# A change to a kernel

A Trainium2 kernel in raw Bass. Each change is traced through the code before it is run; then its result is given, and at the end why.

## The inputs

From the reference program:

~~~python
kernel_name = 'mk_cond_resid_d2_seqx_r4_488e15'
~~~

The reference program's inputs, by name, type and shape:

~~~text
x: float32 [4, 512, 256]
cond_1024: float32 [4, 256]
L0_cond_base_up: float32 [256, 256]
L0_cond_base_down: float32 [256, 256]
L0_cond_ln_gamma: float32 [256]
L0_cond_ln_beta: float32 [256]
L0_cond_W1: float32 [256, 256]
L0_cond_bias1: float32 [256]
L0_cond_W2: float32 [256, 8192]
L0_cond_bias2: float32 [8192]
L1_cond_Wx: float32 [256, 256]
L1_cond_Wh: float32 [256, 256]
L1_cond_b: float32 [256]
~~~

## The kernel

This version passes the check below. Parts that the changes do not touch are left out, as marked.

~~~python
from contextlib import ExitStack
import concourse.bass as bass
from concourse import mybir
F32 = mybir.dt.float32
BF16 = mybir.dt.bfloat16
ALU = mybir.AluOpType
ACT = mybir.ActivationFunctionType
AX = mybir.AxisListType
P = 128
RANK = 8
LN_EPS = 1e-5
TS = 16
PAIR = 2 * TS
NPART = 3
def adaptive_lowrank_then_recurrence(nc, x, cond, base_up, base_down, ln_gamma, ln_beta, W1, bias1, W2,
                                     bias2, Wx, Wh, b_rnn, out):
    B, T, D = x.shape
    K2 = D // P
    NTYPE = 4
    A1, B1, A2, B2 = range(NTYPE)
    Q = B * RANK
# ... lines 22 to 32 stand in the diff
    assert B * PAIR == P
    assert Q == 32 and K2 == 2 and D == 256 and T == 512 and NCH == 4
    with ExitStack() as ctx:
        def sb(name, shape, dt=F32):
            return ctx.enter_context(nc.sbuf_tensor(name, shape, dt))
        def sem(name):
            return ctx.enter_context(nc.semaphore(name))
        bank = [ctx.enter_context(nc.psum_tensor(f"bank{i}", [P, 512], F32)) for i in range(8)]
        cond_sb = sb("cond_sb", [B, D])
        gamma_sb = sb("gamma_sb", [B, D])
# ... lines 43 to 49 stand in the diff
        down_sb = sb("down_sb", [P, K2, D])
        wx_sb = sb("wx_sb", [P, K2, D])
        wh_sb = sb("wh_sb", [P, K2, D])
        b_rows = sb("b_rows", [NPART, D])
        zeros = sb("zeros", [P, P])
        ident = sb("ident", [P, P])
# ... lines 56 to 62 stand in the diff
        std = sb("std", [B, 1])
        rstd = sb("rstd", [B, 1])
        cn = sb("cn", [B, D])
        eps_sb = sb("eps_sb", [B, 1])
        cT = sb("cT", [P, K2, B])
# ... lines 68 to 79 stand in the diff
        xT = sb("xT", [P, K2, B, T])
        u_sb = sb("u_sb", [P, B, P])
        v_sb = sb("v_sb", [Q, 2, B, HQ])
        mid0 = sb("mid0", [P, K2, B, P])
        mid_fill = sb("mid_fill", [P, K2, P])
        x2T = sb("x2T", [P, K2, T * B])
        whp = [sb(f"whp{i}", [P, K2, D], BF16) for i in range(NPART)]
        wxp = [sb(f"wxp{i}", [P, K2, D], BF16) for i in range(NPART)]
        wres = sb("wres", [P, 2, K2, D])
        b_part = sb("b_part", [NPART, 2, D], BF16)
        b_res = sb("b_res", [NPART, 2, D])
        b3 = sb("b3", [NPART, NPART, D])
        b3h = sb("b3h", [P, D], BF16)
        xp = [sb(f"xp{i}", [P, K2, TC], BF16) for i in range(NPART)]
        x_res = sb("x_res", [P, K2, TC])
        h_ring = w2_sb[:, :, A2:].rearrange("p k j n -> p k (j n)")[:, :, 0:RING * W].rearrange(
# ... lines 96 to 99 left out
        y_sb = sb("y_sb", [P, K2, B, PAIR])
        o_sb = sb("o_sb", [P, D])
# ... lines 102 to 104 left out
        ld_cond = sem("ld_cond")
        ld_gb = sem("ld_gb")
        ld_w1 = sem("ld_w1")
        ld_bias2 = sem("ld_bias2")
# ... lines 109 to 119 stand in the diff
        std_ready = sem("std_ready")
        cn_ready = sem("cn_ready")
        condT_ready = sem("condT_ready")
# ... lines 123 to 127 left out
        tr_ready = sem("tr_ready")
        tr_moved = sem("tr_moved")
        upT_psum = sem("upT_psum")
# ... lines 131 to 136 stand in the diff
        b1T_ready = sem("b1T_ready")
        u_psum = sem("u_psum")
        u_ready = sem("u_ready")
        v_psum = sem("v_psum")
        v_ready = sem("v_ready")
        mid_psum = sem("mid_psum")
        mid_ready = sem("mid_ready")
        up_psum = sem("up_psum")
        x2_first = sem("x2_first")
        x2_rest = sem("x2_rest")
        a2m_ready = sem("a2m_ready")
        b1m_ready = sem("b1m_ready")
        low_psum = sem("low_psum")
        low_moved = sem("low_moved")
        rows_psum = sem("rows_psum")
        rows_moved = sem("rows_moved")
        fmid_psum = sem("fmid_psum")
        fmid_ready = sem("fmid_ready")
        fup_psum = sem("fup_psum")
        x2_fill = sem("x2_fill")
# ... lines 157 to 168 left out
        y_ready = sem("y_ready")
        yT_ready = sem("yT_ready")
        o_ready = sem("o_ready")
# ... lines 172 to 199 stand in the diff
            for pair in range(NPAIR):
                body(pair, pair == 0, pair == NPAIR - 1)
        @block.sync
        def _(sp):
            w2v = W2.rearrange("(k p) (j n) -> k p j n", p=P, j=NTYPE)
            def load_x(n):
# ... lines 206 to 215 stand in the diff
            sp.dma_start(wx_sb[:], Wx.rearrange("(k p) n -> p k n", p=P)).then_inc(ld_rnn, 16)
            sp.dma_start(wh_sb[:], Wh.rearrange("(k p) n -> p k n", p=P)).then_inc(ld_rnn, 16)
            load_w2(1)
            for n in range(1, NTT):
                load_x(n)
            def write_pair(done_pair):
                sp.wait_ge(o_ready, done_pair + 1)
                for b in range(B):
                    sp.dma_start(out[b, bass.ds(done_pair * PAIR, PAIR), :],
                                 o_sb[PAIR * b:PAIR * (b + 1), :]).then_inc(out_done, 16)
            def output(pair, first, last):
                if not first:
                    write_pair(pair - 1)
                if last:
                    write_pair(pair)
            over_pairs(output)
            sp.wait_ge(out_done, 16 * B * NPAIR)
        @block.gpsimd
        def _(pool):
            nc.gpsimd.memset(zeros[:], 0.0).then_inc(pool_step, 1)
            nc.gpsimd.memset(ones[:], 1.0).then_inc(const_ready, 1)
            nc.gpsimd.memset(b3h[:], 0.0).then_inc(pool_step, 1)
            nc.gpsimd.memset(eps_sb[:], LN_EPS).then_inc(const_ready, 1)
            pool.wait_ge(pool_step, 2)
            nc.gpsimd.affine_select(out=ident[:], in_=zeros[:], compare_op=ALU.not_equal, fill=1.0, base=0,
                                    pattern=[[-1, P]], channel_multiplier=1).then_inc(const_ready, 1)
            nc.gpsimd.affine_select(out=sel3[:].rearrange("p q r -> p (q r)"), in_=zeros[:],
                                    compare_op=ALU.not_equal, fill=1.0, base=0,
# ... lines 244 to 251 stand in the diff
                ins.then_inc(pool_step, 1)
                pool.wait_ge(pool_step, count[0])
            def parts(src, dst):
                then_wait(nc.gpsimd.tensor_copy(dst[0][:], src[:]))
                then_wait(nc.gpsimd.tensor_tensor(wres[:, 0], src[:], dst[0][:], ALU.subtract))
                then_wait(nc.gpsimd.tensor_copy(dst[1][:], wres[:, 0]))
                then_wait(nc.gpsimd.tensor_tensor(wres[:, 1], wres[:, 0], dst[1][:], ALU.subtract))
                return nc.gpsimd.tensor_copy(dst[2][:], wres[:, 1])
# ... lines 260 to 267 left out
            row = ident[0:NPART, 0:NPART]
            then_wait(nc.gpsimd.tensor_scalar(b3[:, 0], b_part[:, 0], row[:, 0:1], None, ALU.mult))
            then_wait(nc.gpsimd.tensor_scalar(b3[:, 1], b_part[:, 1], row[:, 1:2], None, ALU.mult))
            then_wait(nc.gpsimd.tensor_scalar(b3[:, 2], b_res[:, 1], row[:, 2:3], None, ALU.mult))
            then_wait(nc.gpsimd.tensor_tensor(b3[:, 0], b3[:, 0], b3[:, 1], ALU.add))
            nc.gpsimd.tensor_tensor(b3h[0:NPART], b3[:, 0], b3[:, 2], ALU.add).then_inc(bp_ready, 1)
            pool.wait_ge(ld_rnn, 32)
# ... lines 275 to 294 stand in the diff
            for m in range(K2):
                nc.scalar.copy(h_start[:, m, 0:B], bank[7][:, B * m:B * (m + 1)]).then_inc(h_ready, 1)
            for k in range(K2):
                act.wait_ge(tr_ready, k + 1)
                nc.scalar.copy(xT[:, k, :, 0:P], bank[6 - k][:].rearrange("p (b t) -> p b t", b=B)).then_inc(
                    tr_moved, 1)
            act.wait_ge(hpre_ready, 1)
            act.wait_ge(ld_w1, 32)
            for m in range(K2):
                nc.scalar.activation(gT[:, m, :], bank[7][:, 32 + B * m:32 + B * (m + 1)], ACT.Gelu,
# ... lines 305 to 316 stand in the diff
                nc.scalar.copy(xp[0][:], x2T[:, :, bass.ds(col0, TC)]).then_inc(xp1_ready, 1)
            def x_part2(tile_no):
                act.wait_ge(xr_ready, tile_no + 1)
                nc.scalar.copy(xp[1][:], x_res[:]).then_inc(xp2_ready, 1)
            act.wait_ge(x2_first, K2)
            x_part1(0)
            x_part2(0)
            def move_rows(done_pair):
                act.wait_ge(yT_ready, K2 * (done_pair + 1))
# ... lines 326 to 337 stand in the diff
                for s in range(PAIR):
                    tile, i = 2 * pair + s // TS, s % TS
                    for m in range(K2):
                        act.wait_ge(z_ready, 2 * PAIR * pair + 2 * s + m + 1)
                        zt = zbank(s // TS, s % 2, m)[:, B * (s % TS // 2):B * (s % TS // 2 + 1)]
                        nc.scalar.activation(h_ring[:, m, slot(pair, s), 0:B], zt, ACT.Tanh).then_inc(h_ready, 1)
                    if not (last and s >= TS):
                        if i == 0:
                            if tile + 1 in REST:
                                act.wait_ge(x2_rest, REST[tile + 1])
                            if (tile + 1) % (P // TS) == 0:
                                act.wait_ge(x2_fill, B * K2 * ((tile + 1) // (P // TS)))
                            if tile > 2:
                                act.wait_ge(y_ready, tile - 2)
                            x_part1((PAIR * pair + TS * (s // TS + 1)) * B)
                        if i == 1:
# ... lines 354 to 362 stand in the diff
            over_pairs(states)
        @block.vector
        def _(dve):
            steps = [0]
            def then_wait(ins):
                steps[0] += 1
                ins.then_inc(dve_step, 1)
# ... lines 370 to 375 left out
            then_wait(nc.vector.tensor_scalar(cn[:], cond_sb[:], mv[:, 0:1], rstd[:], ALU.subtract, ALU.mult))
            dve.wait_ge(ld_gb, 32)
            then_wait(nc.vector.tensor_tensor(cn[:], cn[:], gamma_sb[:], ALU.mult))
            nc.vector.tensor_tensor(cn[:], cn[:], beta_sb[:], ALU.add).then_inc(cn_ready, 1)
            dve.wait_ge(const_ready, 4)
            nc.vector.tensor_reduce(rmask[:], sel3[:].rearrange("p q r -> p r q"), AX.X, ALU.add)
            then_wait(nc.vector.tensor_reduce(bmask[:], sel3[:].rearrange("p (j b) r -> p b j r", b=B), AX.XY,
                                              ALU.add))
            dve.wait_ge(cT_psum, 1)
            nc.vector.tensor_copy(cT[:].rearrange("p k b -> p (k b)"),
# ... lines 386 to 421 stand in the diff
            def x_res1(tile_no, col0):
                dve.wait_ge(xp1_ready, tile_no + 1)
                nc.vector.tensor_tensor(x_res[:], x2T[:, :, bass.ds(col0, TC)], xp[0][:],
                                        ALU.subtract).then_inc(xr_ready, 1)
            def x_part3(tile_no):
                dve.wait_ge(xp2_ready, tile_no + 1)
                nc.vector.tensor_tensor(xp[2][:], x_res[:], xp[1][:], ALU.subtract).then_inc(xp3_ready, 1)
            dve.wait_ge(x2_first, K2)
            x_res1(0, 0)
            x_part3(0)
            def output_sum(p, col0, in_pair):
                if p == 0 and not (isinstance(in_pair, int) and in_pair == 0):
                    dve.wait_ge(yT_ready, K2 * in_pair)
                for k in range(K2):
                    last = nc.vector.tensor_tensor(
                        y_sb[:, k, :, TS * p:TS * (p + 1)],
                        x2T[:, k, bass.ds(col0, TC)].rearrange("p (t b) -> p b t", b=B),
# ... lines 439 to 474 stand in the diff
                    q = s % 2
                    tile, i = 2 * pair + s // TS, s % TS
                    for k in range(K2):
                        dve.wait_ge(h_ready, 2 * PAIR * pair + 2 * s + k + 1)
# ... lines 479 to 481 left out
                    for k in range(K2):
                        dve.wait_ge(r_ready, 2 * PAIR * pair + 2 * s + k + 1)
                        nc.vector.tensor_tensor(l_ring[:, k, q, 0:B], r_ring[:, k, q, 0:B], r_hi[:, k, q, 0:B],
                                                ALU.subtract).then_inc(l_ready, 1)
                    if not (last and s >= TS):
                        if i == 1:
                            x_res1(tile + 1, (PAIR * pair + TS * (s // TS + 1)) * B)
                        if i == 2:
                            x_part3(tile + 1)
                    if s == SUMS and not first:
                        output_sum(1, (PAIR * pair - TS) * B, pair - 1)
                    if s == TS + SUMS:
# ... lines 494 to 505 stand in the diff
            over_pairs(residues)
        @block.tensor
        def _(pe):
            zeros_h = zeros[:].bitcast(BF16)
            pe.wait_ge(pool_step, 1)
            for _ in range(WARM):
                nc.tensor.matmul(bank[0][:, 0:D], zeros_h[:, 0:P], zeros_h[:, 0:D], start=True, stop=True)
            pe.wait_ge(const_ready, 4)
            pe.wait_ge(ld_cond, 16)
            for k in range(K2):
# ... lines 516 to 524 stand in the diff
                for b in range(B):
                    last = nc.tensor.transpose(bank[6 - k][:, P * b:P * (b + 1)], x_sb[:, b, 0, P * k:P * (k + 1)],
                                               ident[:])
                last.then_inc(tr_ready, 1)
            def base_down_product(m, k):
                pe.wait_ge(tr_moved, k + 1)
                nc.tensor.matmul(columns(bank[4 + m][:]), down_sb[:, k, P * m:P * (m + 1)], xT[:, k, :, 0:P],
                                 start=(k == 0), stop=False, skip_group_check=True)
# ... lines 533 to 570 stand in the diff
                last = nc.tensor.transpose(bank[7][:, 16 + B * k:16 + B * (k + 1)], cn[:, P * k:P * (k + 1)],
                                           ident[0:B, 0:B])
            last.then_inc(cT_psum, 1)
            pe.wait_ge(ld_down, 16)
            base_down_product(0, 0)
            pe.wait_ge(ld_w1, 32)
            pe.wait_ge(cT_ready, 1)
            for m in range(K2):
                for k in range(K2):
# ... lines 580 to 628 stand in the diff
                if halves[0] == 0 and pairs[0] == (0, 0):
                    nc.tensor.matmul(zb, b3h[:, P * m:P * (m + 1)], ones[:], start=True, stop=False,
                                     skip_group_check=True)
                for k in halves:
                    for w, v in pairs:
# ... lines 634 to 639 stand in the diff
                    if not (isinstance(done_pair, int) and done_pair == 0):
# ... lines 641 to 688 stand in the diff
                last.then_inc(rows_psum, 1)
            def recurrence(pair, first, last):
                for s in range(PAIR):
                    p, q = s // TS, s % 2
                    tile, i = 2 * pair + p, s % TS
                    col0 = B * (s % TS // 2)
                    done = 2 * PAIR * pair + 2 * s
                    def product(part, k, m, rhs, stop=False):
                        n = B if stop else W
                        return nc.tensor.matmul(zbank(p, q, m)[:, col0:col0 + n], whp[part][:, k, P * m:P * (m + 1)],
                                                rhs[:, 0:n],
                                                start=False, stop=stop, skip_group_check=True)
                    for k in range(K2):
                        pe.wait_ge(h_ready, done + k + 1)
# ... lines 703 to 705 left out
                    pe.wait_ge(r_ready, done + 1)
# ... lines 707 to 709 left out
                    pe.wait_ge(r_ready, done + 2)
                    for part in range(2):
                        product(part, 1, 0, r_hi[:, 1, q, :])
                    pe.wait_ge(l_ready, done + 1)
                    product(0, 0, 0, l_ring[:, 0, q, :])
                    pe.wait_ge(l_ready, done + 2)
                    product(0, 1, 0, l_ring[:, 1, q, :], stop=True).then_inc(z_ready, 1)
                    for part in range(2):
                        product(part, 1, 1, r_hi[:, 1, q, :])
                    product(0, 0, 1, l_ring[:, 0, q, :])
# ... lines 720 to 745 stand in the diff
            pe.wait_ge(wxp_ready, 1)
            pe.wait_ge(bp_ready, 1)
            for arrived, pairs in ((xp1_ready, PAIRS6[0:3]), (xp2_ready, PAIRS6[3:5]), (xp3_ready, PAIRS6[5:6])):
                pe.wait_ge(arrived, 1)
                for q in range(2):
                    for m in range(K2):
                        input_products(0, q, m, range(K2), pairs)
# ... lines 753 to 773 left out
~~~

## The check

Each version is built for the chip and then run in the instruction-level simulator with its race detector on. The run must end, and the outputs must be finite and agree with the reference within bounds. A version can fail by a data race, a semaphore race, a deadlock, NaN or inf, wrong values, a read of memory that it has not written, or a refusal by the build. The simulator fills memory that was never written with NaN and refuses most reads of bytes that still belong to an earlier tile. The race detector takes semaphore waits and drains, with what follows from them, as order. Queue order serves between TensorE's matmuls and transposes, except in the row-tile case below; on another engine it does not order a compute instruction's write after an earlier compute instruction's read, whatever the distance. It also counts as data races, when nothing orders them, two engines on one PSUM bank and 32-partition quadrant, reads included; two matmuls from different row tiles of one tiling mode into one bank and quadrant; and two Pool instructions in which different Q7 cores both read or both write the same 16 partitions, the cores being counted from each operand's start partition. A wait on an engine's compute instruction covers its earlier compute instructions. Most reads of SBUF or PSUM bytes last written under another tensor's name are refused, padding included.

## Change 1, to the kernel above

~~~diff
--- before.py
+++ after.py
@@ -22,11 +22,13 @@
     WCOL = D * RANK
     CH = 512
     NCH = WCOL // CH
+    NPC = NCH // 2
     NTT = T // P
     NTILE = T // TS
     NPAIR = NTILE // 2
     RING = 2 * PAIR
     TC = TS * B
+    DC = CH // RANK
     W = 52
     HQ = P // 2
     WARM = 16
@@ -43,7 +45,7 @@
         beta_sb = sb("beta_sb", [B, D])
         w1_sb = sb("w1_sb", [P, K2, D])
         bias1_sb = sb("bias1_sb", [P, K2])
-        bias2_sb = sb("bias2_sb", [NTYPE, WCOL])
+        bias2_sb = sb("bias2_sb", [2 * NTYPE, NPC, CH])
         w2_sb = sb("w2_sb", [P, K2, NTYPE, WCOL])
         x_sb = sb("x_sb", [P, B, NTT, D])
         up_sb = sb("up_sb", [P, K2, D])
@@ -56,7 +58,7 @@
         sel3 = sb("sel3", [P, P // RANK, RANK])
         rmask = sb("rmask", [P, RANK])
         bmask = sb("bmask", [P, B])
-        quadrant = sb("quadrant", [NTYPE, NTYPE, Q])
+        quadrant = sb("quadrant", [2 * NTYPE, 2 * NTYPE, Q])
         ones = sb("ones", [P, TC // 2], BF16)
         stats = sb("stats", [B, 6])
         mv = sb("mv", [B, 2])
@@ -68,12 +70,11 @@
         gT = sb("gT", [P, K2, B])
         gRep = sb("gRep", [P, K2, B, RANK])
         wmul = sb("wmul", [P, 2, CH])
-        fac = sb("fac", [P, D])
+        fac = [sb(f"fac{h}", [P, NPC, 2, DC]) for h in range(2)]
         a2T = sb("a2T", [P, K2, Q])
         b1T = sb("b1T", [P, K2, Q])
-        facm = sb("facm", [P, B, D])
-        b1m = sb("b1m", [Q, B, D])
-        b2s = sb("b2s", [P, D])
+        a2m = sb("a2m", [P, B, D])
+        b1m = sb("b1m", [P, B, D])
         upT = sb("upT", [P, K2, D])
         wd = sb("wd", [P, B, K2, D])
         wu = sb("wu", [P, B, K2, D])
@@ -109,11 +110,12 @@
         ld_x = [sem(f"ld_x{n}") for n in range(NTT)]
         ld_down = sem("ld_down")
         ld_up = sem("ld_up")
-        ld_w2 = [[[sem(f"ld_w2_{h}_{c}_{k}") for k in range(K2)] for c in range(NCH)] for h in range(2)]
+        ld_w2 = [[[sem(f"ld_w2_{h}_{c}_{k}") for k in range(K2)] for c in range(NPC)] for h in range(2)]
         ld_b = sem("ld_b")
         ld_rnn = sem("ld_rnn")
         const_ready = sem("const_ready")
         pool_step = sem("pool_step")
+        zeroed = sem("zeroed")
         dve_step = sem("dve_step")
         quadrant_ready = sem("quadrant_ready")
         var_ready = sem("var_ready")
@@ -131,6 +133,10 @@
         upT_ready = sem("upT_ready")
         w_ready = [sem(f"w_ready{h}") for h in range(2)]
         fac_ready = [sem(f"fac_ready{h}") for h in range(2)]
+        a2_ready = sem("a2_ready")
+        b2_ready = sem("b2_ready")
+        a1_ready = sem("a1_ready")
+        b1_ready = sem("b1_ready")
         a2T_psum = sem("a2T_psum")
         a2T_ready = sem("a2T_ready")
         b1T_psum = sem("b1T_psum")
@@ -172,28 +178,42 @@
         out_done = sem("out_done")
         block = ctx.enter_context(nc.Block())
         HALVES = ((A2, B2), (A1, B1))
+        ROWS0, ROWS1 = slice(0, Q), slice(2 * Q, 3 * Q)
+        ODD0, ODD1 = slice(Q, 2 * Q), slice(3 * Q, 4 * Q)
+        def factor(h, rows):
+            return fac[h][rows].rearrange("p c e n -> p (c e n)")
         def slot(pair, s):
             return (PAIR * pair + s) % RING
         def state_before(pair, s, k):
             return h_start[:, k] if pair == 0 and s == 0 else h_ring[:, k, slot(pair, s - 1)]
         def state_hi_before(pair, s, k):
             return h_start_hi[:, k] if pair == 0 and s == 0 else h_hi[:, k, slot(pair, s - 1)]
-        SUMS, TURN, ROWS, PREFETCH = 3, 4, 5, 8
-        LOW, UNIT, ROWS_STEP = 1, 3, 12
+        SUMS, TURN, ROWS = 3, 4, 5
+        FILL, NJ, TURN_ROWS = 10, 5, 12
+        FIRST_J = 2
         NUNIT = B * (NTT - 1)
-        REST = {2: 2, 4: 5, 6: 6}
-        def unit_of(tile):
-            return 1 + (tile - UNIT) // B, (tile - UNIT) % B
-        def is_unit(tile):
-            return UNIT <= tile < UNIT + NUNIT
+        NMAKE = B * 8
+        NFILL = NMAKE + 4 * (NUNIT - B)
+        MOVE = (4, 5, 8, 9, 10)
+        REST = {2: 2, 4: 4, 6: 6}
+        INPUTS = (11, 11, 0, 11, 10, 9)
+        LOW_DOWN, LOW_UP, MID, UP = range(4)
+        def job(tile, j):
+            n = NJ * tile + j - FIRST_J
+            if not 0 <= n < NFILL:
+                return None
+            if n < NMAKE:
+                b, w = n // 8, n % 8
+                return (LOW_DOWN, LOW_UP, MID, UP)[w // 2], b, w % 2
+            return (MID, UP)[(n - NMAKE) % 4 // 2], B + (n - NMAKE) // 4, (n - NMAKE) % 2
+        def unit_of(u):
+            return 1 + u // B, u % B
+        def last_unit(u):
+            return B * K2 * (u // B + 1)
         def zbank(p, q, m):
             return bank[4 * p + 2 * q + m]
-        def low_out(tile, s):
-            return bank[4 * (1 - tile % 2) + 1 + s % 3][:, P:P + D]
-        def fmid_out(tile, m):
-            return bank[4 * (1 - tile % 2) + 1 + m][:, P:2 * P]
-        def fup_out(tile, n):
-            return bank[4 * (1 - tile % 2) + 3 - 2 * n][:, P:2 * P]
+        def job_out(tile, j):
+            return bank[4 * (1 - tile % 2) + 1 + j % 3][:, P:P + D]
         def rows_out(tile):
             return bank[4 * (1 - tile % 2) + 3][:, 2 * P:4 * P]
         def over_pairs(body):
@@ -206,10 +226,11 @@
                 sp.dma_start(x_sb[:, :, n], x[:, P * n:P * (n + 1)].rearrange("b p d -> p b d")).then_inc(ld_x[n], 16)
             def load_w2(h):
                 j = min(HALVES[h])
-                for c in range(NCH):
+                for c in range(NPC):
                     for k in range(K2):
-                        sp.dma_start(w2_sb[:, k, j:j + 2, CH * c:CH * (c + 1)],
-                                     w2v[k, :, j:j + 2, CH * c:CH * (c + 1)]).then_inc(ld_w2[h][c][k], 16)
+                        sp.dma_start(w2_sb[:, k, j:j + 2, 2 * CH * c:2 * CH * (c + 1)],
+                                     w2v[k, :, j:j + 2, 2 * CH * c:2 * CH * (c + 1)]).then_inc(ld_w2[h][c][k], 16)
+            sp.dma_start(w1_sb[:], W1.rearrange("(k p) n -> p k n", p=P)).then_inc(ld_w1, 16)
             load_x(0)
             sp.dma_start(down_sb[:], base_down.rearrange("(k p) n -> p k n", p=P)).then_inc(ld_down, 16)
             load_w2(0)
@@ -244,8 +265,12 @@
                                     pattern=[[-RANK, P // RANK], [-1, RANK]],
                                     channel_multiplier=1).then_inc(const_ready, 1)
             pool.wait_ge(const_ready, 4)
-            nc.gpsimd.tensor_copy(quadrant[:], ident[0:NTYPE, 0:NTYPE].unsqueeze(2).broadcast_to(
-                [NTYPE, NTYPE, Q])).then_inc(quadrant_ready, 1)
+            nc.gpsimd.tensor_copy(quadrant[:], ident[0:2 * NTYPE, 0:2 * NTYPE].unsqueeze(2).broadcast_to(
+                [2 * NTYPE, 2 * NTYPE, Q])).then_inc(quadrant_ready, 1)
+            for h in range(2):
+                nc.gpsimd.memset(fac[h][:], 0.0).then_inc(zeroed, 1)
+            nc.gpsimd.memset(a2m[:], 0.0).then_inc(zeroed, 1)
+            nc.gpsimd.memset(b1m[:], 0.0).then_inc(zeroed, 1)
             count = [2]
             def then_wait(ins):
                 count[0] += 1
@@ -275,20 +300,24 @@
             parts(wx_sb, wxp).then_inc(wxp_ready, 1)
             pool.wait_ge(wxp_ready, 1)
             parts(wh_sb, whp).then_inc(whp_ready, 1)
-            pool.wait_ge(w_ready[0], NCH)
+            pool.wait_ge(w_ready[0], NPC)
             nc.gpsimd.memset(h_ring[:, :, :, B:W], 0.0).then_inc(pad_ready, 1)
         @block.scalar
         def _(act):
             act.dma_start(cond_sb[:], cond).then_inc(ld_cond, 16)
-            act.dma_start(bias2_sb[:], bias2.rearrange("(j n) -> j n", j=NTYPE)).then_inc(ld_bias2, 16)
-            act.dma_start(w1_sb[:], W1.rearrange("(k p) n -> p k n", p=P)).then_inc(ld_w1, 16)
             act.dma_start(gamma_sb[:], ln_gamma.partition_broadcast(B)).then_inc(ld_gb, 16)
             act.dma_start(beta_sb[:], ln_beta.partition_broadcast(B)).then_inc(ld_gb, 16)
             act.dma_start(bias1_sb[:], bias1.rearrange("(k p) -> p k", p=P),
                           allow_slow_non_contiguous=True).then_inc(ld_w1, 16)
+            for h in range(2):
+                for t in range(2):
+                    j = min(HALVES[h]) + t
+                    act.dma_start(bias2_sb[NTYPE * h + 2 * t:NTYPE * h + 2 * (t + 1)],
+                                  bias2.rearrange("(j c e n) -> j e c n", j=NTYPE, e=2, n=CH)[j]).then_inc(ld_bias2, 16)
             act.wait_ge(const_ready, 4)
             act.wait_ge(var_ready, 1)
             nc.scalar.activation(std[:], mv[:, 1:2], ACT.Sqrt, bias=eps_sb[:]).then_inc(std_ready, 1)
+            nc.scalar.preload_act_table(ACT.Gelu)
             act.dma_start(up_sb[:], base_up.rearrange("(k p) n -> p k n", p=P)).then_inc(ld_up, 16)
             act.dma_start(b_rows[:], b_rnn.partition_broadcast(NPART)).then_inc(ld_b, 16)
             act.wait_ge(condT_ready, 1)
@@ -305,12 +334,19 @@
                                      bias=bias1_sb[:, m:m + 1]).then_inc(g_ready, 1)
             act.wait_ge(upT_psum, 1)
             nc.scalar.copy(upT[:].rearrange("p k n -> p (k n)"), bank[6][:]).then_inc(upT_ready, 1)
+            act.wait_ge(fac_ready[0], NPC)
+            act.wait_ge(zeroed, 4)
+            nc.scalar.copy(fac[0][ROWS1, :, 1], fac[0][ODD1, :, 0]).then_inc(b2_ready, 1)
             act.wait_ge(a2T_psum, 1)
             nc.scalar.copy(a2T[:].rearrange("p k q -> p (k q)"), bank[7][:, 64:64 + K2 * Q]).then_inc(a2T_ready, 1)
+            for b in range(B):
+                nc.scalar.mul(a2m[ROWS1, b], factor(0, ROWS0), bmask[ROWS0, b:b + 1]).then_inc(a2m_ready, 1)
             for m in range(K2):
                 act.wait_ge(mid_psum, m + 1)
                 nc.scalar.activation(mid0[:, m].rearrange("p b t -> p (b t)"), bank[4 + m][:], ACT.Gelu).then_inc(
                     mid_ready, 1)
+            act.wait_ge(fac_ready[1], NPC)
+            nc.scalar.copy(fac[1][ROWS0, :, 1], fac[1][ODD0, :, 0]).then_inc(a1_ready, 1)
             act.wait_ge(b1T_psum, 1)
             nc.scalar.copy(b1T[:].rearrange("p k q -> p (k q)"), bank[7][:, 128:128 + K2 * Q]).then_inc(b1T_ready, 1)
             def x_part1(col0):
@@ -326,12 +362,14 @@
                 if not (isinstance(done_pair, int) and done_pair == 0):
                     act.wait_ge(out_done, 16 * B * done_pair)
                 nc.scalar.copy(o_sb[:], zbank(1, 0, 0)[:, D:2 * D]).then_inc(o_ready, 1)
-            def fill_mid(tile, m):
-                act.wait_ge(fmid_psum, K2 * (tile - UNIT) + m + 1)
-                nc.scalar.activation(mid_fill[:, m], fmid_out(tile, m), ACT.Gelu).then_inc(fmid_ready, 1)
+            def mask_b1(b):
+                nc.scalar.mul(b1m[ROWS0, b], factor(1, ROWS1), bmask[ROWS1, b:b + 1]).then_inc(b1m_ready, 1)
+            def fill_mid(tile, j, u, m):
+                act.wait_ge(fmid_psum, K2 * u + m + 1)
+                nc.scalar.activation(mid_fill[:, m], job_out(tile, j)[:, 0:P], ACT.Gelu).then_inc(fmid_ready, 1)
             def fill_rows(tile):
-                n, b = unit_of(tile + 1)
-                act.wait_ge(rows_psum, tile + 1 - UNIT + 1)
+                n, b = unit_of(tile)
+                act.wait_ge(rows_psum, tile + 1)
                 nc.scalar.copy(xT[:, :, b, P * n:P * (n + 1)],
                                rows_out(tile).rearrange("p (k t) -> p k t", k=K2)).then_inc(rows_moved, 1)
             def states(pair, first, last):
@@ -354,9 +392,11 @@
                             x_part2(tile + 1)
                     if s == ROWS and not first:
                         move_rows(pair - 1)
-                    if is_unit(tile) and i in (2, 3):
-                        fill_mid(tile, i - 2)
-                    if is_unit(tile + 1) and i == ROWS_STEP:
+                    if tile == 0 and 2 <= i < 2 + B:
+                        mask_b1(i - 2)
+                    if i < FILL and i % 2 == 1 and (made := job(tile, i // 2)) and made[0] == MID:
+                        fill_mid(tile, i // 2, made[1], made[2])
+                    if tile < NUNIT and i == TURN_ROWS:
                         fill_rows(tile)
                 if last:
                     move_rows(pair)
@@ -386,36 +426,36 @@
                                   bank[7][:, 16:16 + K2 * B]).then_inc(cT_ready, 1)
             dve.wait_ge(g_ready, 2)
             nc.vector.tensor_copy(gRep[:], gT[:].unsqueeze(3).broadcast_to([P, K2, B, RANK])).then_inc(grep_ready, 1)
-            DC = CH // RANK
             def keep_rank(h, c):
-                rows = slice(Q * min(HALVES[h]), Q * min(HALVES[h]) + 2 * Q)
                 dve.wait_ge(w_ready[h], c + 1)
-                tmp = wmul[rows, c % 2].rearrange("p (d r) -> p d r", r=RANK)
+                tmp = wmul[:, c].rearrange("p (d r) -> p d r", r=RANK)
                 then_wait(nc.vector.tensor_tensor(
-                    tmp, bank[c][rows, :].rearrange("p (d r) -> p d r", r=RANK),
-                    rmask[rows].unsqueeze(1).broadcast_to([2 * Q, DC, RANK]), ALU.mult))
-                nc.vector.tensor_reduce(fac[rows, DC * c:DC * (c + 1)], tmp, AX.X, ALU.add).then_inc(fac_ready[h], 1)
+                    tmp, bank[NPC * h + c][:].rearrange("p (d r) -> p d r", r=RANK),
+                    rmask[:].unsqueeze(1).broadcast_to([P, DC, RANK]), ALU.mult))
+                nc.vector.tensor_reduce(fac[h][:, c, 0], tmp, AX.X, ALU.add).then_inc(fac_ready[h], 1)
                 dve.wait_ge(fac_ready[h], c + 1)
-            for c in range(NCH):
+            dve.wait_ge(zeroed, 4)
+            for c in range(NPC):
                 keep_rank(0, c)
-            keep_rank(1, 0)
+            nc.vector.tensor_copy(fac[0][ROWS0, :, 1], fac[0][ODD0, :, 0]).then_inc(a2_ready, 1)
             dve.wait_ge(u_psum, 1)
-            rows = slice(Q * B2, Q * (B2 + 1))
-            nc.vector.tensor_tensor(u_sb[rows], bank[6][rows, :].rearrange("p (b t) -> p b t", b=B),
-                                    bmask[rows].unsqueeze(2).broadcast_to([Q, B, P]), ALU.mult).then_inc(u_ready, 1)
-            for c in range(1, NCH):
+            nc.vector.tensor_tensor(u_sb[ROWS1], bank[6][ROWS1, :].rearrange("p (b t) -> p b t", b=B),
+                                    bmask[ROWS1].unsqueeze(2).broadcast_to([Q, B, P]), ALU.mult).then_inc(u_ready, 1)
+            for c in range(NPC):
                 keep_rank(1, c)
+            nc.vector.tensor_copy(fac[1][ROWS1, :, 1], fac[1][ODD1, :, 0]).then_inc(b1_ready, 1)
             def mask_v(h):
                 dve.wait_ge(v_psum, h + 1)
                 nc.vector.tensor_tensor(v_sb[:, h],
-                                        bank[6][0:Q, B * HQ * h:B * HQ * (h + 1)].rearrange("p (b t) -> p b t", b=B),
+                                        bank[6 + h][0:Q, 0:B * HQ].rearrange("p (b t) -> p b t", b=B),
                                         bmask[0:Q].unsqueeze(2).broadcast_to([Q, B, HQ]), ALU.mult).then_inc(
                                             v_ready, 1)
             def make_x2(n, t0, t1):
                 return nc.vector.scalar_tensor_tensor(
                     out=x2T[:, n].rearrange("p (t b) -> p b t", b=B)[:, :, t0:t1], in0=xT[:, n, :, t0:t1], scalar=2.0,
                     in1=bank[4 + n][:].rearrange("p (b t) -> p b t", b=B)[:, :, t0:t1], op0=ALU.mult, op1=ALU.add)
-            mask_v(0)
+            for h in range(2):
+                mask_v(h)
             for n in range(K2):
                 dve.wait_ge(up_psum, n + 1)
                 make_x2(n, 0, PAIR).then_inc(x2_first, 1)
@@ -439,36 +479,21 @@
                         h_ring[:, k, slot(in_pair, TS * p):slot(in_pair, TS * p) + TS, 0:B].rearrange("p t b -> p b t"), ALU.add)
                 last.then_inc(y_ready, 1)
             def rest_of_first_quarter(i):
-                if i in (0, 3):
-                    make_x2(i // 3, PAIR, 2 * PAIR).then_inc(x2_rest, 1)
-                if i == 4:
-                    mask_v(1)
-                if 5 <= i < 9:
-                    n, quarter = (i - 5) // 2, 2 + (i - 5) % 2
-                    dve.wait_ge(up_psum, K2 + n + 1)
+                if i in (0, 3, 4, 5, 6, 7):
+                    n, quarter = ((1, 1), (0, 1), (1, 2), (1, 3), (0, 2), (0, 3))[max(0, i - 2)]
+                    if quarter >= 2:
+                        dve.wait_ge(up_psum, K2 + n + 1)
                     make_x2(n, PAIR * quarter, PAIR * (quarter + 1)).then_inc(x2_rest, 1)
-                if i == 11:
-                    nc.vector.tensor_copy(b2s[Q * A2:Q * (A2 + 1)], fac[Q * B2:Q * (B2 + 1)]).then_inc(a2m_ready, 1)
-                if i >= 12:
-                    b = i - 12
-                    nc.vector.tensor_scalar(facm[Q * A2:Q * (A2 + 1), b], fac[Q * A2:Q * (A2 + 1)],
-                                            bmask[Q * A2:Q * (A2 + 1), b:b + 1], None, ALU.mult).then_inc(a2m_ready, 1)
-            def move_low(which, i):
-                j = i - 3
-                dve.wait_ge(low_psum, B * K2 * which + j + 1)
-                b, k = j // K2, j % K2
-                dst, base = (wd, down_sb) if which == 0 else (wu, upT)
-                nc.vector.tensor_tensor(dst[:, b, k], low_out(LOW + which, j), base[:, k], ALU.add).then_inc(
-                    low_moved, 1)
-            def mask_b1(b):
-                nc.vector.tensor_scalar(b1m[:, b], fac[Q * B1:Q * (B1 + 1)], bmask[Q * B1:Q * (B1 + 1), b:b + 1],
-                                        None, ALU.mult).then_inc(b1m_ready, 1)
-            def fill_x2(tile, n):
-                t, b = unit_of(tile)
-                dve.wait_ge(fup_psum, K2 * (tile - UNIT) + n + 1)
+            def move_low(tile, j, which, b, k):
+                dve.wait_ge(low_psum, 4 * b + 2 * (which - LOW_DOWN) + k + 1)
+                dst, base = (wd, down_sb) if which == LOW_DOWN else (wu, upT)
+                nc.vector.tensor_tensor(dst[:, b, k], job_out(tile, j), base[:, k], ALU.add).then_inc(low_moved, 1)
+            def fill_x2(tile, j, u, n):
+                t, b = unit_of(u)
+                dve.wait_ge(fup_psum, K2 * u + n + 1)
                 nc.vector.scalar_tensor_tensor(
                     out=x2T[:, n].rearrange("p (t b) -> p b t", b=B)[:, b, P * t:P * (t + 1)],
-                    in0=xT[:, n, b, P * t:P * (t + 1)], scalar=2.0, in1=fup_out(tile, n), op0=ALU.mult,
+                    in0=xT[:, n, b, P * t:P * (t + 1)], scalar=2.0, in1=job_out(tile, j)[:, 0:P], op0=ALU.mult,
                     op1=ALU.add).then_inc(x2_fill, 1)
             def residues(pair, first, last):
                 for s in range(PAIR):
@@ -494,12 +519,11 @@
                         output_sum(0, PAIR * pair * B, pair)
                     if tile == 0:
                         rest_of_first_quarter(i)
-                    if tile in (LOW, LOW + 1) and 3 <= i < 11:
-                        move_low(tile - LOW, i)
-                    if tile == LOW and 11 <= i < 15:
-                        mask_b1(i - 11)
-                    if is_unit(tile) and i in (6, 8):
-                        fill_x2(tile, (i - 6) // 2)
+                    if i in MOVE and (made := job(tile, MOVE.index(i))):
+                        if made[0] in (LOW_DOWN, LOW_UP):
+                            move_low(tile, MOVE.index(i), *made)
+                        if made[0] == UP:
+                            fill_x2(tile, MOVE.index(i), made[1], made[2])
                 if last:
                     dve.wait_ge(h_ready, 2 * PAIR * (pair + 1) + 2)
                     output_sum(1, (PAIR * pair + TS) * B, pair)
@@ -516,9 +540,9 @@
                 last = nc.tensor.transpose(bank[7][:, B * k:B * (k + 1)], cond_sb[:, P * k:P * (k + 1)],
                                            ident[0:B, 0:B])
             last.then_inc(condT_ready, 1)
-            def bias_product(c):
-                nc.tensor.matmul(bank[c][:], quadrant[:].rearrange("j i q -> j (i q)"),
-                                 bias2_sb[:, CH * c:CH * (c + 1)], start=True, stop=False, skip_group_check=True)
+            def bias_product(h, c):
+                nc.tensor.matmul(bank[NPC * h + c][:], quadrant[:, NTYPE * h:NTYPE * (h + 1)].rearrange("j i q -> j (i q)"),
+                                 bias2_sb[:, c], start=True, stop=False, skip_group_check=True)
             def columns(ps, b=B):
                 return ps.rearrange("p (b t) -> p b t", b=b)
             def first_transposes(k):
@@ -533,38 +557,37 @@
             def w_products(h, c):
                 for k in range(K2):
                     pe.wait_ge(ld_w2[h][c][k], 16)
-                    for j in HALVES[h]:
-                        last = nc.tensor.matmul(bank[c][Q * j:Q * (j + 1), :],
+                    for g in range(NTYPE):
+                        j, e = HALVES[h][0] + g // 2, 2 * c + g % 2
+                        last = nc.tensor.matmul(bank[NPC * h + c][Q * g:Q * (g + 1), :],
                                                 gRep[:, k].rearrange("p b r -> p (b r)"),
-                                                w2_sb[:, k, j, CH * c:CH * (c + 1)], start=False,
+                                                w2_sb[:, k, j, CH * e:CH * (e + 1)], start=False,
                                                 stop=(k == K2 - 1), skip_group_check=True)
                 last.then_inc(w_ready[h], 1)
-            def factor_transposes(j, h, col0, done):
+            def factor_transposes(h, rows, col0, done):
                 for k in range(K2):
-                    pe.wait_ge(fac_ready[h], NCH // K2 * (k + 1))
                     last = nc.tensor.transpose(bank[7][:, col0 + Q * k:col0 + Q * (k + 1)],
-                                               fac[Q * j:Q * (j + 1), P * k:P * (k + 1)],
-                                               ident[Q * j:Q * (j + 1), Q * j:Q * (j + 1)])
+                                               factor(h, rows)[:, P * k:P * (k + 1)], ident[rows, rows])
                 last.then_inc(done, 1)
             def base_up_product(n, k):
                 nc.tensor.matmul(bank[4 + n][:], upT[:, k, P * n:P * (n + 1)],
                                  mid0[:, k].rearrange("p b t -> p (b t)"), start=(k == 0), stop=False,
                                  skip_group_check=True)
             def v_product(h, k):
-                last = nc.tensor.matmul(columns(bank[6][0:Q, B * HQ * h:B * HQ * (h + 1)]), b1T[:, k],
+                last = nc.tensor.matmul(columns(bank[6 + h][0:Q, 0:B * HQ]), b1T[:, k],
                                         mid0[:, k, :, HQ * h:HQ * (h + 1)], start=(k == 0), stop=(k == K2 - 1))
                 if k == K2 - 1:
                     last.then_inc(v_psum, 1)
             def a1_product(h, n):
                 pe.wait_ge(v_ready, h + 1)
-                nc.tensor.matmul(columns(bank[4 + n][:])[:, :, HQ * h:HQ * (h + 1)], fac[Q * A1:Q * (A1 + 1), P * n:P * (n + 1)],
+                nc.tensor.matmul(columns(bank[4 + n][:])[:, :, HQ * h:HQ * (h + 1)], factor(1, ROWS0)[:, P * n:P * (n + 1)],
                                  v_sb[:, h], start=False, stop=(h == 1), skip_group_check=True).then_inc(up_psum, 1)
             pe.wait_ge(ld_x[0], 16)
             first_transposes(0)
             first_transposes(1)
-            pe.wait_ge(ld_bias2, 16)
+            pe.wait_ge(ld_bias2, 16 * NTYPE)
             pe.wait_ge(quadrant_ready, 1)
-            bias_product(0)
+            bias_product(0, 0)
             pe.wait_ge(cn_ready, 1)
             pe.wait_ge(h_ready, 2)
             for k in range(K2):
@@ -580,49 +603,50 @@
                     last = nc.tensor.matmul(bank[7][:, 32 + B * m:32 + B * (m + 1)], w1_sb[:, k, P * m:P * (m + 1)],
                                             cT[:, k, :], start=(k == 0), stop=(k == K2 - 1))
             last.then_inc(hpre_ready, 1)
-            bias_product(1)
             base_down_product(0, 1)
-            bias_product(2)
+            bias_product(0, 1)
             pe.wait_ge(grep_ready, 1)
             w_products(0, 0)
-            base_down_product(1, 0)
-            w_products(0, 1)
-            bias_product(3)
-            base_down_product(1, 1)
-            w_products(0, 2)
+            for k in range(K2):
+                base_down_product(1, k)
             pe.wait_ge(ld_up, 16)
             for i in range(K2 * K2):
                 last = nc.tensor.transpose(bank[6][:, P * i:P * (i + 1)],
                                            up_sb[:, i % K2, P * (i // K2):P * (i // K2 + 1)], ident[:])
             last.then_inc(upT_psum, 1)
-            w_products(0, 3)
-            w_products(1, 0)
-            factor_transposes(A2, 0, 64, a2T_psum)
+            w_products(0, 1)
+            bias_product(1, 0)
+            bias_product(1, 1)
+            pe.wait_ge(a2_ready, 1)
+            factor_transposes(0, ROWS0, 64, a2T_psum)
             pe.wait_ge(upT_ready, 1)
             pe.wait_ge(a2T_ready, 1)
             for k in range(K2):
-                last = nc.tensor.matmul(columns(bank[6][Q * B2:Q * (B2 + 1), :]), a2T[:, k], xT[:, k, :, 0:P],
+                last = nc.tensor.matmul(columns(bank[6][ROWS1, :]), a2T[:, k], xT[:, k, :, 0:P],
                                         start=(k == 0), stop=(k == K2 - 1))
             last.then_inc(u_psum, 1)
-            w_products(1, 1)
+            pe.wait_ge(b2_ready, 1)
             pe.wait_ge(u_ready, 1)
             for m in range(K2):
-                nc.tensor.matmul(columns(bank[4 + m][:]), fac[Q * B2:Q * (B2 + 1), P * m:P * (m + 1)],
-                                 u_sb[Q * B2:Q * (B2 + 1)], start=False, stop=True, skip_group_check=True).then_inc(
-                                     mid_psum, 1)
-            w_products(1, 2)
+                nc.tensor.matmul(columns(bank[4 + m][:]), factor(0, ROWS1)[:, P * m:P * (m + 1)], u_sb[ROWS1],
+                                 start=False, stop=True, skip_group_check=True).then_inc(mid_psum, 1)
+            w_products(1, 0)
             pe.wait_ge(mid_ready, K2)
             for k in range(K2):
                 base_up_product(0, k)
-            w_products(1, 3)
+            w_products(1, 1)
             for k in range(K2):
                 base_up_product(1, k)
-            factor_transposes(B1, 1, 128, b1T_psum)
+            pe.wait_ge(b1_ready, 1)
+            factor_transposes(1, ROWS1, 128, b1T_psum)
             pe.wait_ge(b1T_ready, 1)
-            for k in range(K2):
-                v_product(0, k)
-            for n in range(K2):
-                a1_product(0, n)
+            for h in range(2):
+                for k in range(K2):
+                    v_product(h, k)
+            pe.wait_ge(a1_ready, 1)
+            for h in range(2):
+                for n in range(K2):
+                    a1_product(h, n)
             PAIRS6 = [(0, 0), (1, 0), (2, 0), (0, 1), (1, 1), (0, 2)]
             def input_products(p, q, m, halves, pairs=PAIRS6):
                 zb = zbank(p, q, m)[:, 0:TC // 2]
@@ -634,6 +658,17 @@
                         rhs = xp[v][:, k].rearrange("p (t q b) -> p t q b", q=2, b=B)[:, :, q, :]
                         nc.tensor.matmul(zb, wxp[w][:, k, P * m:P * (m + 1)], rhs, start=False, stop=False,
                                          skip_group_check=True)
+            def input_product(p, n):
+                q, m, i = n // 26, n // 13 % K2, n % 13
+                zb = zbank(p, q, m)[:, 0:TC // 2]
+                if i == 0:
+                    nc.tensor.matmul(zb, b3h[:, P * m:P * (m + 1)], ones[:], start=True, stop=False,
+                                     skip_group_check=True)
+                else:
+                    k, (w, v) = (i - 1) // 6, PAIRS6[(i - 1) % 6]
+                    rhs = xp[v][:, k].rearrange("p (t q b) -> p t q b", q=2, b=B)[:, :, q, :]
+                    nc.tensor.matmul(zb, wxp[w][:, k, P * m:P * (m + 1)], rhs, start=False, stop=False,
+                                     skip_group_check=True)
             def output_transpose(done_pair, n):
                 if n == 0:
                     pe.wait_ge(y_ready, 2 * done_pair + 2)
@@ -641,48 +676,41 @@
                         pe.wait_ge(o_ready, done_pair)
                 nc.tensor.transpose(zbank(1, 0, 0)[:, D + P * n:D + P * (n + 1)],
                                     y_sb[:, n].rearrange("p b t -> p (b t)"), ident[:]).then_inc(yT_ready, 1)
-            def rest_of_first_quarter(i):
-                if i in (0, 1):
-                    v_product(1, i)
-                if i in (4, 5):
-                    a1_product(1, i - 4)
-            def low_product(which, i):
-                b, k = i // K2, i % K2
-                if which == 0:
-                    pe.wait_ge(a2m_ready, b + 2)
-                    left, right = facm[Q * A2:Q * (A2 + 1), b], b2s[Q * A2:Q * (A2 + 1), :]
+            def low_product(tile, j, e, which, b, k):
+                if which == LOW_DOWN:
+                    pe.wait_ge(a2m_ready, b + 1)
+                    left, right = a2m, fac[0]
                 else:
                     pe.wait_ge(b1m_ready, b + 1)
-                    left, right = b1m[:, b], fac[Q * A1:Q * (A1 + 1), :]
-                if i >= 3:
-                    pe.wait_ge(low_moved, B * K2 * which + i - 2)
-                nc.tensor.matmul(low_out(LOW + which, i), left[:, P * k:P * (k + 1)], right, start=True,
-                                 stop=True).then_inc(low_psum, 1)
-            def unit_product(tile, i):
-                t, b = unit_of(tile)
-                u, n, k = tile - UNIT, i // 2 % K2, i % K2
-                if i == 0:
+                    left, right = b1m, fac[1]
+                ins = nc.tensor.matmul(job_out(tile, j)[:, P * e:P * (e + 1)], left[:, b, P * k:P * (k + 1)],
+                                       right[:, e].rearrange("p e n -> p (e n)"), start=True, stop=True)
+                if e == 1:
+                    ins.then_inc(low_psum, 1)
+            def mid_product(tile, j, k, u, m):
+                t, b = unit_of(u)
+                if k == 0 and m == 0:
                     pe.wait_ge(rows_moved, u + 1)
-                if i == 2 and u > 0:
-                    pe.wait_ge(x2_fill, K2 * u)
-                if i == 4:
+                    if u < B:
+                        pe.wait_ge(low_moved, 4 * (b + 1))
+                    else:
+                        pe.wait_ge(x2_fill, K2 * (u - 1))
+                ins = nc.tensor.matmul(job_out(tile, j)[:, 0:P], wd[:, b, k, P * m:P * (m + 1)],
+                                       xT[:, k, b, P * t:P * (t + 1)], start=(k == 0), stop=(k == K2 - 1))
+                if k == K2 - 1:
+                    ins.then_inc(fmid_psum, 1)
+            def up_product(tile, j, k, u, n):
+                b = unit_of(u)[1]
+                if k == 0 and n == 0:
                     pe.wait_ge(fmid_ready, K2 * (u + 1))
-                if i < 4:
-                    ins = nc.tensor.matmul(fmid_out(tile, n), wd[:, b, k, P * n:P * (n + 1)],
-                                           xT[:, k, b, P * t:P * (t + 1)], start=(k == 0), stop=(k == K2 - 1))
-                    if k == K2 - 1:
-                        ins.then_inc(fmid_psum, 1)
-                else:
-                    ins = nc.tensor.matmul(fup_out(tile, n), wu[:, b, k, P * n:P * (n + 1)], mid_fill[:, k],
-                                           start=(k == 0), stop=(k == K2 - 1))
-                    if k == K2 - 1:
-                        ins.then_inc(fup_psum, 1)
+                ins = nc.tensor.matmul(job_out(tile, j)[:, 0:P], wu[:, b, k, P * n:P * (n + 1)], mid_fill[:, k],
+                                       start=(k == 0), stop=(k == K2 - 1))
+                if k == K2 - 1:
+                    ins.then_inc(fup_psum, 1)
             def turn_rows(tile):
-                n, b = unit_of(tile + 1)
+                n, b = unit_of(tile)
                 if b == 0:
                     pe.wait_ge(ld_x[n], 16)
-                if tile + 1 == UNIT:
-                    pe.wait_ge(low_moved, 2 * B * K2)
                 for k in range(K2):
                     last = nc.tensor.transpose(rows_out(tile)[:, P * k:P * (k + 1)], x_sb[:, b, n, P * k:P * (k + 1)],
                                                ident[:])
@@ -720,26 +748,25 @@
                     product(0, 1, 1, l_ring[:, 1, q, :], stop=True).then_inc(z_ready, 1)
                     if TURN <= s < TURN + K2 and not first:
                         output_transpose(pair - 1, s - TURN)
-                    if tile == 0:
-                        rest_of_first_quarter(i)
-                    if tile in (LOW, LOW + 1) and i < PREFETCH:
-                        low_product(tile - LOW, i)
-                    if is_unit(tile) and i < PREFETCH:
-                        unit_product(tile, i)
-                    if is_unit(tile + 1) and i == ROWS_STEP:
+                    if i < FILL and (made := job(tile, i // 2)):
+                        if made[0] in (LOW_DOWN, LOW_UP):
+                            low_product(tile, i // 2, i % 2, *made)
+                        if made[0] == MID:
+                            mid_product(tile, i // 2, i % 2, made[1], made[2])
+                        if made[0] == UP:
+                            up_product(tile, i // 2, i % 2, made[1], made[2])
+                    if tile < NUNIT and i == TURN_ROWS:
                         turn_rows(tile)
-                    if i >= PREFETCH and not (last and p == 1):
-                        if i == PREFETCH:
+                    if i >= FILL and not (last and p == 1):
+                        if i == FILL:
                             pe.wait_ge(xp3_ready, tile + 2)
                             if p == 0 and not first:
                                 pe.wait_ge(o_ready, pair)
                             if tile == 0:
-                                pe.wait_ge(x2_rest, 4)
-                        e = i - PREFETCH
-                        if i < ROWS_STEP or i > ROWS_STEP + 1:
-                            input_products(1 - p, e // 4, e // 2 % 2, [e % 2])
-                        if i == ROWS_STEP + 1:
-                            input_products(1 - p, 1, 0, range(K2))
+                                pe.wait_ge(x2_rest, 6)
+                        e = i - FILL
+                        for n in range(sum(INPUTS[:e]), sum(INPUTS[:e + 1])):
+                            input_product(1 - p, n)
                 if last:
                     for n in range(K2):
                         output_transpose(pair, n)
~~~

### Trace

1. The diff, hunk by hunk.
 - Constants NPC=2 and DC=64.
 - bias2_sb becomes [8,2,512] and quadrant [8,8,32].
 - fac becomes two tiles [128,2,2,64]; facm and b2s go; a2m and b1m are [128,4,256].
 - New semaphores: zeroed, a2_ready, b2_ready, a1_ready, b1_ready.
 - New job schedule (job, job_out, INPUTS, FILL, MOVE).
 - SP: W1 is loaded first, and W2 loads are 1024 columns wide.
 - Pool: four memsets increment zeroed.
 - ACT: four bias2 loads, a Gelu table preload, factor copies, a2m and b1m masks.
 - DVE: keep_rank over 128 rows, both mask_v calls before make_x2, and a new first-quarter order.
 - PE: bias and W products in banks 0..3, v_product in banks 6 and 7, both halves of a1_product before the recurrence, new fill jobs.

2. Bias loads. `bias2.rearrange("(j c e n) -> j e c n", ...)` has 8192 = 4·2·2·512 elements, so each piece is [2,2,512] and fits `bias2_sb[NTYPE*h+2*t : ...]`. Four DMAs of 16 give 64, and the wait is `16 * NTYPE` = 64. Output group g of half h gets bias row 4h+g, that is j=HALVES[h][0]+g//2 and chunk 2c+g%2. w_products uses `e = 2 * c + g % 2` on the same group. Consistent.

3. Factor layout. Do the parts of fac line up? Reducing [128,512] by 8 gives 64 columns into `fac[h][:, c, 0]`. Rows 0-31 hold the first factor's even chunks, 32-63 its odd ones, 64-95 and 96-127 the second factor's. The copies bring the odd rows into `[ROWS, :, 1]`, so (c e n) runs over d = 64(2c+e)+n, 256 columns. The copies have one input each and 32-row starts at quadrant boundaries.

4. Ordering of fac. DVE waits `zeroed` 4 before its first write and fac_ready after each reduce. ACT waits fac_ready[0] 2 and zeroed 4 before its copy. PE waits a2_ready before the first transposes, b2_ready before the B2 product, b1_ready before the second transposes, a1_ready before a1_product. ACT reads factor(0, ROWS0) for a2m only after a2T_psum, which PE posts after a2_ready. The same path through b1T_psum covers b1m. All of it is ordered.

5. Low products with K=128. a2m is zero except rows 64-95, where the masked A2 stands; fac[0] has B2 there. Zero times finite rows adds nothing, so the sum is A2ᵀB2 for one b. b1m carries B1 in rows 0-31 against A1 in fac[1]. `right[:, e]` takes one c, giving 128 columns, d = 128e onward. Values agree.

6. Space. fac grows by 1 KiB per partition, quadrant by 0.5 KiB; b2s frees 1 KiB and bias2_sb 4 KiB. The total falls.

7. PSUM banks 5, 6 and 7 in the set-up. base_down_product(1,·) writes bank 5 after `tr_moved` 2, waited for in base_down_product(0,1). Bank 7 at column 64 is written after grep_ready, hence after ACT's g_ready reads. v_product(1,·) writes bank 7 after b1T_ready, when ACT has read it. Row tiles: B2 uses row tile 64 and A1 row tile 0 in banks 4 and 5, but mid_psum, ACT and mid_ready stand between them.

8. Banks 4 and 5 at the end of the set-up. PE now runs v_product(0), v_product(1), then a1_product(0,0), (0,1), (1,0), (1,1). Each does `pe.wait_ge(v_ready, h + 1)` and posts up_psum, so the values are 1, 2, 3, 4. The second pair writes bank[4+n], t 64..127, all 128 partitions, after v_ready 2.
 DVE runs mask_v(0), mask_v(1), then
 `dve.wait_ge(up_psum, n + 1)`
 `make_x2(n, 0, PAIR).then_inc(x2_first, 1)`.
 make_x2(0) reads bank 4 after up_psum 1, and make_x2(1) reads bank 5 after up_psum 2. Question: does something hold a1_product(1,n) away from these reads?

9. Test by hand. up_psum 1 is posted by a1_product(0,0), before (1,0). So the wait orders the read after the first product only, not after the product posting 3. In the other direction, a1_product(1,0) waits v_ready 2, which mask_v(1) posts, and mask_v(1) is ahead of make_x2 on DVE, so that covers no read by make_x2. No other wait lies between in either queue. Once mask_v(1) completes, PE may stream (1,0) into bank 4 just as DVE starts reading bank 4.

10. What did the old text have there? Only mask_v(0) came before make_x2; mask_v(1) came at `if i == 4`, after the first reads and after the second-quarter reads at i 0 and 3. So a1_product(1,·), waiting v_ready 2, followed those reads. The new `for h in range(2): mask_v(h)` removes that order, and the up_psum thresholds of the first reads stay 1 and 2.

11. Do disjoint columns help? The read covers t 0..31, the write t 64..127, so the bytes differ. The Trainium skill's PSUM page states that an engine pair on one bank and 32-partition quadrant collides even at disjoint columns. Each bank is 2 KiB, all 128 t of four b, and both instructions span all four quadrants. The check counts this as a data race.

12. The first-quarter reads. At i=0, n=1 quarter 1 reads bank 5 with no up_psum wait, since `if quarter >= 2` guards it. It waits h_ready beforehand, and the state products follow in PE order after the a1 products, so later steps may be covered; the two first reads are not.

13. Remaining parts, briefly. The jobs number 32 + 4·8 = 64; NJ=5 per tile uses tiles 0..13. INPUTS sums to 52 = 4·13, so every input product is issued. REST and x2_rest total 6 by i=7, and PE waits 6 before input products overwrite banks 4 and up at i=10. No earlier deadlock shows: Pool's zeroed memsets precede every wait on them.

14. Weighing. The forecast is a PSUM data race between a1_product(1,n) on PE and make_x2(n, 0, PAIR) on DVE, banks 4 and 5. Nothing orders the pair on any schedule, and it comes before the recurrence starts. The values would otherwise agree.

Verdict before the run: it fails with a data race (chance of passing: 5 in 100).

### Result

The version failed with a data race.

~~~text
PsumBankConflict: PSUM bank conflict (core 0): DVE READ(bank4) and the earlier PE WRITE(bank4) both use PSUM bank 4, partitions 0-31, and nothing orders them: the earlier instruction is PE instruction #95 and engine DVE is only synchronized with PE instructions through #93.
Prior Instruction I-7143 :  PE Matmult wait:S[v_ready]>=2 out=[dt.float32@bank4_set+64:[[512, 128], [128, 4], [1, 64]]] in=[dt.float32@v_sb_set+256:[[512, 32], [1, 256]], dt.float32@fac1_set:[[256, 32], [1, 128]]] start_tensor_calc=False stop_tensor_calc=True tile_size=(32, 128) tile_position=(0, 0)  update:S[up_psum]++1
Current Instruction I-2612 : DVE TensorScalarPtr wait:S[up_psum]>=1 out=[dt.float32@x2T_set:[[4096, 128], [1, 4], [4, 32]]] in=[dt.float32@xT_set:[[4096, 128], [512, 4], [1, 32]], 2, dt.float32@bank4_set:[[512, 128], [128, 4], [1, 32]]] op0=AluOpType.mult reverse0=False op1=AluOpType.add reverse1=False apply_transpose=False is_tensor_scalar_addr=False is_scalar_tensor_tensor=True is_tensor_tensor_scan=False negate_second_output=False  update:S[x2_first]++1
~~~

## Trying a fix

Steps 8 to 11 found this fault. PE instruction #95, waiting `v_ready` 2, is `a1_product(1, 0)`; the DVE read of bank 4 is `make_x2(0, 0, PAIR)`, whose `up_psum` 1 covers PE only through #93. The first reads need thresholds 3 and 4.

~~~diff
--- before.py
+++ after.py
@@ -458,5 +458,5 @@
                 mask_v(h)
             for n in range(K2):
-                dve.wait_ge(up_psum, n + 1)
+                dve.wait_ge(up_psum, K2 + n + 1)
                 make_x2(n, 0, PAIR).then_inc(x2_first, 1)
             def x_res1(tile_no, col0):
~~~

With thresholds 3 and 4, each first read follows the last set-up product into its bank. No cycle appears: `a1_product(1, n)` needs only `v_ready` 2, which both masks post beforehand. Later reads of bank 5 end at i = 5, before the fill job writes it at i = 6, and `x2_rest` 6 guards bank 4. The remaining risk is a second fault in the large new fill schedule, hidden so far. Chance of passing: 84 in 100.

The patched version deadlocked.

~~~text
DeadlockException: Deadlock detected!
simulate(): machine quiescent with 64 timeline(s) still parked — deadlock:
  core 0 I-24524: parked on SemWait { wait: SyncWait { sync_type: semaphore, id: 96, ant_name: Some("barrier_Pool_Activation_PE_DVE_SP_gather"), wait_mode: sem_ge_imm, wait_value: Some(4), wait_reg: None }, receive_overhead_ns: 8 }
  core 0 I-2807: parked on SemWait { wait: SyncWait { sync_type: semaphore, id: 177, ant_name: Some("h_ready"), wait_mode: sem_ge_imm, wait_value: Some(41), wait_reg: None }, receive_overhead_ns: 7 }
  core 0 I-2809: parked on DeviceAcquire { device: Engine { engine: DVE, component: WAIT_STAGE }, role: OTHER, parts: DeviceParts { mask: 65535, mode: 0 } }
  core 0 I-2811: parked on DeviceAcquire { device: Engine { engine: DVE, component: WAIT_STAGE }, role: OTHER, parts: DeviceParts { mask: 65535, mode: 0 } }
[cut]
~~~

### A second try, on top of the first

The bank conflict is gone; it hid a deadlock, of which the message prints only a part before its cut. `h_ready` 41 is the wait of step s = 20 with k = 0, which state 19 must post. At s = 18, tile 1, `job(1, 1)` is n = 4, MID of unit 0, and PE waits there for `low_moved` 4. The fourth move belongs to n = 3, `job(1, 0)`; `MOVE` puts it on DVE at i = 4, s = 20, behind that `h_ready` wait. The added `pe.wait_ge(low_moved, 4 * (b + 1))` closes the circle, and again at b = 1, where PE at i = 8 wants a move of i = 9. MID reads only `wd`, complete at 4 * b + 2; `wu` is first read by `up_product`, so the full count belongs there.

~~~diff
--- before.py
+++ after.py
@@ -693,5 +693,5 @@
                     pe.wait_ge(rows_moved, u + 1)
                     if u < B:
-                        pe.wait_ge(low_moved, 4 * (b + 1))
+                        pe.wait_ge(low_moved, 4 * b + 2)
                     else:
                         pe.wait_ge(x2_fill, K2 * (u - 1))
@@ -704,4 +704,6 @@
                 if k == 0 and n == 0:
                     pe.wait_ge(fmid_ready, K2 * (u + 1))
+                    if u < B:
+                        pe.wait_ge(low_moved, 4 * (b + 1))
                 ins = nc.tensor.matmul(job_out(tile, j)[:, 0:P], wu[:, b, k, P * n:P * (n + 1)], mid_fill[:, k],
                                        start=(k == 0), stop=(k == K2 - 1))
~~~

The MID jobs of units 0 to 3 need moves from tile 0, tile 2 at i = 5 (PE at i = 8), tile 3 and tile 5. The UP jobs need tile 1 at i = 4 (PE at i = 6), tile 2, tile 4 at i = 5 (PE at i = 8) and tile 5. All come earlier. Bank reuse three jobs later is ordered by `l_ready` or `h_ready`. The left-out lines keep a third fault possible. Chance of passing: 87 in 100.

The patched version passed the check.

The run confirms both waits together on the check (no chip run): bank 4 and 5 reads follow all set-up products, and the hang is gone. The fault is cured; given up is the first reads' chance to go before the second-half products. "and again at b = 1" is false: DVE's i = 9 needs state 8, whose `z_ready` PE posts before its job of i = 8. No run tested the added `up_product` wait alone.

## Why change 1 failed

The first fault: two engines may use one PSUM bank and quadrant only where a wait orders them, disjoint columns or not, as the Trainium skill's PSUM page states. In the old kernel `mask_v(1)` ran at `i == 4`, after the first reads, so the second-half products came later. A chip would be harmed too where the accesses overlap: that page reports an error and wrong data for a TensorE write with a VectorE read.

The second fault: a wait in PE's queue must count only posts that DVE can make without PE's later steps. DVE's step i needs state i - 1, so while PE stands at a fill job of step i, DVE gets no further than step i + 1. The move wanted at i = 2 came at i = 4. At b = 1 the distance is one step, which by this count closes no circle; that was not run alone, and the lines that post `r_ready` are left out.

The trace in hindsight. The forecast was right. Step 9 decided it, with step 10 on the lost order and step 11 on the bank rule. One sentence is false on the printed code: step 14's "The values would otherwise agree", since without the race the version hangs, as the first try's run shows. Step 12 left the i=0 read half open: its `h_ready` waits, 1 and 2, are met by the two `h_start` copies, so bank 5 there is likely exposed as well (not run alone); in the patched version the earlier wait for `up_psum` 4 covers it. Step 13 says no earlier deadlock shows; that holds for the `zeroed` waits, but the later one in tile 1 went unseen there. The patched version waits for 2 moves at that place.

To carry over. When a change moves the mask that releases a later matmul ahead of reads of the same PSUM bank, check that some wait keeps that matmul and those reads apart, even where the columns are disjoint. When it also sets a new schedule, check for each wait that the post it counts does not need a later step of the waiting engine.
